# A change to a kernel

A Trainium2 kernel in raw Bass. Each change is traced through the code before it is run; then its result is given, and at the end why.

## The inputs

The reference program's inputs, by name, type and shape:

~~~text
x: float32 [8, 512, 256]
ctx_768: float32 [8, 1024, 192]
L0_xattn_w_q: float32 [256, 1024]
L0_xattn_w_kv: float32 [192, 2048]
L0_xattn_w_out: float32 [1024, 256]
L0_xattn_b_out: float32 [256]
L0_ffn_Wr: float32 [256, 8]
L0_ffn_br: float32 [8]
L0_ffn_W1: float32 [8, 256, 256]
L0_ffn_b1: float32 [8, 256]
L0_ffn_W2: float32 [8, 256, 256]
L0_ffn_b2: float32 [8, 256]
L1_xattn_q_w: float32 [256, 256]
L1_xattn_q_b: float32 [256]
L1_xattn_k_w: float32 [256, 192]
L1_xattn_k_b: float32 [256]
L1_xattn_v_w: float32 [256, 192]
L1_xattn_v_b: float32 [256]
L1_xattn_o_w: float32 [256, 256]
L1_xattn_o_b: float32 [256]
L1_ffn_W_in: float32 [256, 1024]
L1_ffn_b_in: float32 [1024]
L1_ffn_W_out: float32 [1024, 256]
L1_ffn_b_out: float32 [256]
~~~

## The kernel

This version passes the check below. Parts that the changes do not touch are left out, as marked.

~~~python
from contextlib import ExitStack
import concourse.bass as bass
from concourse import mybir
F32 = mybir.dt.float32
F32R = mybir.dt.float32r
I32 = mybir.dt.int32
U32 = mybir.dt.uint32
ALU = mybir.AluOpType
ACT = mybir.ActivationFunctionType
AX = mybir.AxisListType
P = 128
B, NQ, D = 8, 512, 256
# ... lines 13 to 15 left out
KT = NK // P
# ... lines 17 to 19 left out
NP = H0 // 2
# ... lines 21 to 27 left out
QD = 32
# ... lines 29 to 36 left out
class Pair:
    def __init__(self, b, p, half, parity):
        self.g = b * NP + p
        self.p = p
        self.set = parity
        self.loads = b * (NP // 2) + half + 1
def pair(b, p):
# ... lines 44 to 49 stand in the diff
    dve.wait_ge(s_ln, before + 4)
    nc.vector.memset(veps, 0.0).then_inc(s_ln, 1)
    for qt in range(QT):
        nc.vector.bn_aggr(mv[:, qt, :], stats[:, qt, :]).then_inc(s_ln, 1)
    dve.wait_ge(s_ln, before + 9)
    nc.vector.tensor_scalar(veps, mv[:, :, 1], EPS, None, ALU.add).then_inc(s_ln, 1)
def scale_rows(nc, dve, xb, mv, rstd, xn, s_rstd, count, s_done):
    dve.wait_ge(s_rstd, count)
    for qt in range(QT):
        nc.vector.tensor_scalar(xn[:, qt, :], xb[qt], mv[:, qt, 0:1], rstd[:, qt:qt + 1],
                                ALU.subtract, ALU.mult).then_inc(s_done, 1)
def normalise_rows(nc, dve, xb, stats, mv, veps, rstd, xn, s_ln, s_rstd, b, count):
    row_statistics(nc, dve, xb, stats, mv, veps[:], s_ln, 14 * b)
    scale_rows(nc, dve, xb, mv, rstd, xn, s_rstd, count, s_ln)
def first_attention(nc, ident, ident_r, ones, mhalf, d, wk_parts, ctx_parts, x_next):
    with ExitStack() as ctx:
# ... lines 66 to 82 left out
        stats = sb("stats", [P, QT, 6])
        mv = sb("mv", [P, QT, 2])
        veps = sb("veps", [P, QT])
        rstd = sb("rstd", [P, QT])
        xn = sb("xn", [P, QT, D])
# ... lines 88 to 113 left out
        s_wh = sem("weights_high")
# ... lines 115 to 118 left out
        s_cs = sem("ctx_parts_stored")
        s_xin = sem("x_in")
# ... lines 121 to 126 left out
        s_ln = sem("ln_steps")
        s_rstd = sem("rstd")
        s_bias = sem("bias_added")
        s_tr = sem("transposed")
        s_xnT = sem("xnT_ready")
        s_vps = sem("v_projected")
        s_va = sem("v_kept_by_act")
        s_vd = sem("v_kept_by_dve")
        s_kq = sem("kq_projected")
        s_hi = sem("kq_split_hi")
        s_lo = sem("kq_split_lo")
# ... lines 138 to 168 left out
        def _(sp):
# ... lines 170 to 173 left out
            def load_w(pr, col):
                u = pr.set
                sp.dma_start(wq[:, u], d["wq"][bass.ds(col, 1)].rearrange("a (c k) n -> k (a c) n", k=P)
                             ).then_inc(s_w[u], 16)
                sp.dma_start(wk[:, u, :, :].bitcast(F32),
                             wk_parts[bass.ds(col, 1), :, :, :].rearrange("a p c n -> p (a c) n")
                             ).then_inc(s_w[u], 16)
# ... lines 181 to 183 left out
            def stack(nx, loading=None):
                u = nx.set
                heads = (slice(0, HD0), slice(HD0, P))
                def move(dst, src):
# ... lines 188 to 193 stand in the diff
                for hd in range(2):
                    move(q_hl[heads[0], u, hd, :], qz[heads[hd], hd, :])
                    move(q_hm[heads[0], u, hd, :], qz[heads[hd], hd, :])
                sp.wait_ge(s_lo, 3 * nx.g + 2)
                for hd in range(2):
                    move(q_hl[heads[1], u, hd, :], ql_n[heads[hd], :])
                sp.wait_ge(s_hi, 3 * nx.g + 3)
                for hd in range(2):
                    move(k_hh[heads[0], u, hd, :], kh_n[heads[hd], :])
                    move(k_hh[heads[1], u, hd, :], kh_n[heads[hd], :])
                sp.wait_ge(s_lo, 3 * nx.g + 3)
                for hd in range(2):
                    move(k_lm[heads[0], u, hd, :], kl_n[heads[hd], :])
            def load_context(b):
                sp.dma_start(ctx_raw[:, 0, :], d["ctxT"][bass.ds(b, 1), 0:P, :].rearrange("a k n -> k (a n)")
                             ).then_inc(s_ctx, 16)
                sp.dma_start(ctx_raw[0:DC1, 1, :],
                             d["ctxT"][bass.ds(b, 1), P:DC, :].rearrange("a k n -> k (a n)")
                             ).then_inc(s_ctx, 16)
# ... lines 213 to 215 left out
            def batch(b, first, last):
                if not last:
                    sp.wait_ge(s_cl, 2 * (b + 1))
                    sp.dma_start(x_in[:], x_view[:, bass.ds((b + 1) * QT, QT), :]).then_inc(s_xin, 16)
                sp.wait_ge(s_cl, 2 * (b + 1))
                for c, part in enumerate((ctx_high, ctx_low, ctx_tail)):
                    sp.dma_start(ctx_parts[bass.ds(b, 1), :, c, :].rearrange("a p k -> p (a k)"),
                                 part[:].bitcast(F32)).then_inc(s_cs, 16)
                sp.wait_ge(s_va, KT // 2 * (b + 1))
# ... lines 225 to 248 stand in the diff
            sp.dma_start(raw_k[:, 0, :].rearrange("p (a n) -> p a n", a=NP),
                         d["wk"][:, 0:P, :].rearrange("a k n -> k a n")).then_inc(s_raw, 16)
            sp.dma_start(raw_k[0:DC1, 1, :].rearrange("p (a n) -> p a n", a=NP),
# ... lines 252 to 254 left out
            sp.wait_ge(s_wh, 6)
# ... lines 256 to 259 left out
                             pieces_k[:, c, :].bitcast(F32).rearrange("p (a n) -> p a n", a=NP)
                             ).then_inc(s_ws, 16)
            sp.wait_ge(s_ws, 64)
# ... lines 263 to 270 stand in the diff
            batch(B - 1, False, True)
            store(B - 1)
            sp.wait_ge(s_xs, 16 * B)
            sp.wait_ge(s_cs, 48 * B)
        @block.tensor
        def _(pe):
            def turn_queries(b):
                pe.wait_ge(s_ln, 14 * (b + 1))
                for c in range(DCH):
                    for qt in range(QT):
                        mm = pe.transpose(ps_m[:, c, qt * P:(qt + 1) * P], xn[:, qt, c * P:(c + 1) * P],
                                          ident[:])
                mm.then_inc(s_tr, 1)
            def project_k(pr):
                u = pr.set
                for n in range(2):
                    keys = slice(n * 512, (n + 1) * 512)
                    for context, piece, rows in ctx_weights:
                        mm = pe.matmul(ps_m[:, n, :], wk[0:rows, u, piece, :], context[:, keys],
                                       start=(piece == 0 and context is ctx_weights[0][0]), stop=(piece == 3))
                    mm.then_inc(s_kq, 1)
            def project_q(pr):
# ... lines 293 to 297 left out
                pe.matmul(ps_x[:], wq[:, u, 1, :], xnT[:, 1, :], start=False, stop=True).then_inc(s_kq, 1)
            def max_scores(pr, c):
                hd, qt, n = c // (MS // 2), c // 2 % QT, c % 2
                if c == 0:
                    pe.wait_ge(s_lo, 3 * pr.g + 3)
                elif c >= 2:
# ... lines 304 to 306 left out
            def max_rows(pr):
# ... lines 308 to 310 left out
                if isinstance(pr.g, int) and pr.g == 0:
                    pe.wait_ge(s_lo, 2)
                elif not (isinstance(pr.g, int) and pr.g == 1):
# ... lines 314 to 318 left out
            def scores(pr, t, among=None):
# ... lines 320 to 328 left out
                if among is not None:
# ... lines 330 to 343 left out
            def denominators(pr, nx, nn):
                if nn is not None:
                    pe.wait_ge(s_lo, 3 * nn.g + 2)
                elif nx is not None:
# ... lines 348 to 355 left out
            def attend(pr, nx, nn, turned=None):
                todo = [(nx, c) for c in range(MS)] if nx is not None else []
                def maxima(count):
                    for _ in range(min(count, len(todo))):
                        max_scores(*todo.pop(0))
# ... lines 361 to 372 stand in the diff
                pe.wait_ge(s_vp[pr.set], 16 * pr.loads)
                pe.wait_ge(s_oraw, pr.g)
                probs_v(pr, 0)
                probs_v(pr, 1)
                maxima(2)
                for t in (3, 4, 5):
                    scores(pr, t, among())
                    maxima(1)
                probs_v(pr, 2)
                probs_v(pr, 3)
                maxima(2)
                scores(pr, 6, among())
                maxima(1)
                assert not todo
# ... lines 387 to 395 stand in the diff
                    project_k(nn)
                probs_v(pr, KT - 2)
                probs_v(pr, KT - 1)
                denominators(pr, nx, nn)
            def project_v(b, t):
                if t >= 2:
                    pe.wait_ge(s_va if t % 2 == 0 else s_vd, KT // 2 * b + t // 2)
                for n in range(2):
                    cols = slice(n * 512, (n + 1) * 512)
                    for context, piece, rows in ctx_weights:
                        mm = pe.matmul(ps_t[t % 2][:, n, :], context[:, t * P:(t + 1) * P], wv[0:rows, piece, cols],
                                       start=(piece == 0 and context is ctx_weights[0][0]), stop=(piece == 3))
                mm.then_inc(s_vps, 1)
            def project_out(b):
                pe.wait_ge(s_ot, NP * (b + 1))
                for qt in range(QT):
                    for hp in range(NP):
                        mm = pe.matmul(out_banks[qt][:, 0:D], oT[:, hp, qt * P:(qt + 1) * P],
                                       wout[:, hp, :], start=(hp == 0), stop=(hp == NP - 1))
# ... lines 415 to 427 stand in the diff
                else:
                    attend(pair(b, NP - 2), pair(b, NP - 1), pair(b + 1, 0), turned=b + 1)
                    attend(pair(b, NP - 1), pair(b + 1, 0), pair(b + 1, 1))
                    for t in range(KT):
# ... lines 432 to 448 stand in the diff
                    max_scores(first, c)
            max_rows(first)
            project_q(pair(0, 1))
# ... lines 452 to 457 stand in the diff
        @block.scalar
        def _(act):
            def exps(pr, t):
# ... lines 461 to 465 left out
            def split_high_k(nx):
                act.wait_ge(s_kq, 3 * nx.g + 3)
                nc.scalar.copy(kh_n[:], ps_m[:].rearrange("p a n -> p (a n)")).then_inc(s_hi, 1)
            def split_high_q(nx):
                act.wait_ge(s_kq, 3 * nx.g + 1)
                if not (isinstance(nx.g, int) and nx.g == 0):
                    act.wait_ge(s_stk, STACKS * nx.g)
                for hd in range(2):
                    rows = slice(hd * HD0, (hd + 1) * HD0)
                    nc.scalar.copy(qz[rows, hd, :], ps_x[rows, :]).then_inc(s_hi, 1)
# ... lines 476 to 483 left out
            def split_context_high(b, c):
                act.wait_ge(s_ctx, 32 * (b + 1))
                if c == 0:
                    out, whole = ctx_high[:], ctx_raw[:, 0, :]
                else:
                    out, whole = ctx_tail[0:DC1, :], ctx_raw[0:DC1, 1, :]
                nc.scalar.copy(out, whole).then_inc(s_ch, 1)
# ... lines 491 to 506 stand in the diff
                keep_o(pr)
            def keep_turned(b):
                act.wait_ge(s_tr, b + 1)
                nc.scalar.copy(xnT[:], ps_m[:]).then_inc(s_xnT, 1)
            def keep_v(b, t):
# ... lines 512 to 522 stand in the diff
                else:
                    attend(pair(b, NP - 2), pair(b, NP - 1), pair(b + 1, 0), turned=b + 1)
                    attend(pair(b, NP - 1), pair(b + 1, 0), pair(b + 1, 1))
                    act.wait_ge(s_vp[0], 16 * (NP // 2) * (b + 1))
# ... lines 527 to 537 left out
            for c in range(2):
                split_context_high(0, c)
            act.wait_ge(s_raw, 64)
            for whole, high, second, _low in split_tasks():
                nc.scalar.copy(high, whole).then_inc(s_wh, 1)
                if second is not None:
                    nc.scalar.copy(second, whole).then_inc(s_wh, 1)
            keep_turned(0)
# ... lines 546 to 557 left out
            with act.Fori(0, B - 1) as b:
# ... lines 559 to 561 left out
        def _(dve):
            rows = [x_in[:, qt, :] for qt in range(QT)]
            first_rows = [x_res[:, qt, :] for qt in range(QT)]
            def split_context_low(b, c):
                dve.wait_ge(s_ch, 2 * b + c + 1)
                if c == 0:
                    low, whole, high = ctx_low[:], ctx_raw[:, 0, :], ctx_high[:]
                else:
                    low, whole, high = ctx_tail[DC1:P, :], ctx_raw[0:DC1, 1, :], ctx_tail[0:DC1, :]
                nc.vector.tensor_tensor(low, whole, high, ALU.subtract).then_inc(s_cl, 1)
            def split_low(nx):
                for hd in range(2):
                    dve.wait_ge(s_hi, 3 * nx.g + 1 + hd)
                    rows = slice(hd * HD0, (hd + 1) * HD0)
                    nc.vector.tensor_tensor(ql_n[rows, :], ps_x[rows, :], qz[rows, hd, :],
                                            ALU.subtract).then_inc(s_lo, 1)
                dve.wait_ge(s_hi, 3 * nx.g + 3)
                nc.vector.tensor_tensor(kl_n[:], ps_m[:].rearrange("p a n -> p (a n)"), kh_n[:],
                                        ALU.subtract).then_inc(s_lo, 1)
# ... lines 581 to 588 left out
                nc.vector.tensor_reduce(mcol[:, :, HD0:HD0 + 2], mhalves[:], AX.X, ALU.max).then_inc(s_mcol, 1)
            def invert(pr, qt):
                if qt == 0:
                    dve.wait_ge(s_den, pr.g + 3)
# ... lines 593 to 601 stand in the diff
                if nx is not None:
# ... lines 603 to 617 stand in the diff
                dve.wait_ge(s_vps, KT * b + t + 1)
# ... lines 619 to 632 stand in the diff
                else:
                    attend(pair(b, NP - 3), pair(b, NP - 1), pair(b + 1, 0), split=b + 1)
                    attend(pair(b, NP - 2), pair(b + 1, 0), pair(b + 1, 1))
                    dve.wait_ge(s_vp[0], 16 * (NP // 2) * (b + 1))
# ... lines 637 to 640 left out
                if not last:
# ... lines 642 to 649 left out
            normalise_rows(nc, dve, first_rows, stats, mv, veps, rstd, xn, s_ln, s_rstd, 0, 1)
            for c in range(2):
                split_context_low(0, c)
            for n, (whole, high, _second, low) in enumerate(split_tasks()):
                dve.wait_ge(s_wh, n // 2 * 3 + n % 2 + 1)
# ... lines 655 to 665 left out
            with dve.Fori(0, B - 1) as b:
# ... lines 667 to 669 left out
        def _(pool):
# ... lines 671 to 674 left out
            def rstd_of(b):
                pool.wait_ge(s_ln, 14 * b + 10)
                nc.gpsimd.tensor_tensor(rstd[:], veps[:], mhalf[:, 0:QT], ALU.pow).then_inc(s_rstd, 1)
# ... lines 678 to 680 left out
                                        ALU.add).then_inc(s_bias, 1)
            def normalise(pr):
                pool.wait_ge(s_rec, QT * (pr.g + 1))
                pool.wait_ge(s_oraw, pr.g + 1)
# ... lines 685 to 695 stand in the diff
                    else:
                        pool.wait_ge(s_acc, (KT - 1) * (g + 1) + t - 1)
# ... lines 698 to 704 stand in the diff
                        normalise(pair_in_loop(b, h, u - 1))
                add_probs(b * NP + NP - 1)
                normalise(pair(b, NP - 2))
                normalise(pair(b, NP - 1))
# ... lines 709 to 711 left out
            rstd_of(0)
            pool.wait_ge(s_const, 32)
            with pool.Fori(0, B - 1) as b:
                batch(b, False)
            batch(B - 1, True)
def experts(nc, x_sb, ident, mhalf, d, x_before):
    with ExitStack() as ctx:
# ... lines 719 to 737 left out
        stats = sb("stats", [P, QT, 6])
        mv = sb("mv", [P, QT, 2])
        veps = sb("veps", [P, QT])
        rstd = sb("rstd", [P, QT])
        xn = sb("xn", [P, QT, D])
# ... lines 743 to 760 left out
        s_ln = sem("ln_steps")
        s_rstd = sem("rstd")
        s_tr = sem("transposed")
        s_xnT = sem("xnT_ready")
# ... lines 765 to 772 left out
        def _(sp):
# ... lines 774 to 784 left out
            with sp.Fori(0, B // 2) as i:
# ... lines 786 to 800 left out
        def _(pe):
# ... lines 802 to 810 left out
            def turn_rows(b):
                pe.wait_ge(s_ln, 14 * (b + 1))
                pe.wait_ge(s_xnT, b)
                for c in range(DCH):
                    for qt in range(QT):
                        mm = pe.transpose(ps_tr[:, c, qt * P:(qt + 1) * P], xn[:, qt, c * P:(c + 1) * P], ident[:])
                mm.then_inc(s_tr, 1)
            def two_batches(i, last):
                for u in range(2):
                    b = 2 * i + u
                    pe.wait_ge(s_xnT, b + 1)
# ... lines 822 to 831 left out
                    if not (last and u):
# ... lines 833 to 843 left out
            with pe.Fori(0, B // 2 - 1) as i:
# ... lines 845 to 847 left out
        def _(act):
            def keep_turned(b):
                act.wait_ge(s_tr, b + 1)
                nc.scalar.copy(xnT[:, :, bass.ds(b * NQ, NQ)], ps_tr[:]).then_inc(s_xnT, 1)
            def two_batches(i, last):
                for u in range(2):
# ... lines 854 to 861 left out
                    if not (last and u):
                        keep_turned(b + 1)
            keep_turned(0)
            with act.Fori(0, B // 2 - 1) as i:
# ... lines 866 to 868 left out
        def _(dve):
# ... lines 870 to 887 left out
            def normalise_batch(b):
                xb = [x_sb[:, bass.ds(b * QT + qt, 1), :].rearrange("p a f -> p (a f)") for qt in range(QT)]
                dve.wait_ge(s_tr, b)
                normalise_rows(nc, dve, xb, stats, mv, veps, rstd, xn, s_ln, s_rstd, b, b + 1)
# ... lines 892 to 902 left out
            with dve.Fori(0, B - 1) as b:
# ... lines 904 to 907 left out
        def _(pool):
            pool.wait_ge(s_rt, 3)
            nc.gpsimd.tensor_tensor(rs8[:], ve8[:], mhalf[0:B, 0:1], ALU.pow).then_inc(s_rp, 1)
            def rstd_of(b):
                pool.wait_ge(s_ln, 14 * b + 10)
                nc.gpsimd.tensor_tensor(rstd[:], veps[:], mhalf[:, 0:QT], ALU.pow).then_inc(s_rstd, 1)
            def two_batches(i, last):
                for u in range(2):
                    b = 2 * i + u
                    if not (last and u):
                        rstd_of(b + 1)
                    pool.wait_ge(s_w[u], 128 * (i + 1))
                    pool.wait_ge(s_ln, 14 * (b + 1))
# ... lines 921 to 929 left out
            rstd_of(0)
            with pool.Fori(0, B // 2 - 1) as i:
                two_batches(i, False)
            two_batches(B // 2 - 1, True)
def second_attention(nc, x_sb, ident, ident_r, mhalf, d, ctx_parts, x_dram, spare, s_win, s_xs):
    with ExitStack() as ctx:
# ... lines 936 to 954 left out
        stats = sb("stats", [P, QT, 6])
        mv = sb("mv", [P, QT, 2])
        veps = sb("veps", [P, QT])
        rstd = sb("rstd", [P, QT])
        xn = spare[:, 0:QT, :]
# ... lines 960 to 982 left out
        s_wh = sem("weights_high")
        s_wl = sem("weights_low")
        s_ctx = sem("ctx_loaded")
        s_ln = sem("ln_steps")
        s_rstd = sem("rstd")
        s_bias = sem("bias_added")
        s_tr = sem("transposed")
        s_xnT = sem("xnT_ready")
        s_vps = sem("v_projected")
        s_vk = sem("v_kept")
        s_kq = sem("vq_projected")
        s_hi = sem("vq_split_hi")
        s_lo = sem("vq_split_lo")
# ... lines 996 to 1031 left out
        def _(sp):
# ... lines 1033 to 1040 left out
            def spread(G, u):
                sp.wait_ge(s_hi, 3 * G + 3)
                for h in range(GH):
                    rows = slice(QD * h, QD * (h + 1))
                    sp.dma_start(qz[rows, u, h, :].bitcast(F32), qh[rows, u, :].bitcast(F32)).then_inc(s_qz, 16)
            def stack(G, n, u, first=False):
                if first:
                    sp.wait_ge(s_lo, 3 * G + 3)
                else:
                    sp.wait_ge(s_mkept, 2 * G)
                for h in range(GH):
                    rows = slice(QD * h, QD * (h + 1))
                    for dst, src in ((0, vh), (1, vh), (2, vl)):
                        sp.dma_start(vs[QD * dst:QD * (dst + 1), u, h, :].bitcast(F32),
                                     src[rows, u, :].bitcast(F32)).then_inc(s_st[u], 16)
                    for dst, src in ((0, qh), (1, ql), (2, qh)):
                        sp.dma_start(qs[QD * dst:QD * (dst + 1), u, h, :].bitcast(F32),
                                     src[rows, u, :].bitcast(F32)).then_inc(s_st[u], 16)
            def load_context(b):
                for c, part in enumerate((ctx_high, ctx_low, ctx_tail)):
                    sp.dma_start(part[:].bitcast(F32),
                                 ctx_parts[bass.ds(b, 1), :, c, :].rearrange("a p k -> p (a k)")
                                 ).then_inc(s_ctx, 16)
            def batch(b, left):
                G = NG * b
                spread(G + 2, 0)
                stack(G + 2, 2, 0)
                if left:
                    sp.wait_ge(s_kq, 3 * (G + 3) + 2)
                    load_context(b + 1)
                spread(G + 3, 1)
                stack(G + 3, 3, 1)
                if left:
                    spread(G + 4, 0)
                    stack(G + 4, 0, 0)
                    spread(G + 5, 1)
                    stack(G + 5, 1, 1)
                else:
                    sp.wait_ge(s_kq, 3 * NG * B)
# ... lines 1080 to 1083 left out
            load_context(0)
            sp.wait_ge(s_fill, FILLS)
            spread(0, 0)
            stack(0, 0, 0, first=True)
            spread(1, 1)
            stack(1, 1, 1, first=True)
            with sp.Fori(0, B - 2) as b:
# ... lines 1091 to 1094 left out
        def _(pe):
            def turn_queries(b, c):
                pe.wait_ge(s_ln, 14 * (b + 1))
                for qt in range(QT):
                    mm = pe.transpose(ps_x[:, qt * P:(qt + 1) * P], xn[:, qt, c * P:(c + 1) * P], ident[:])
                mm.then_inc(s_tr, 1)
            def project(G, n, c, between=None):
                if c > 0:
                    pe.wait_ge(s_lo, 3 * G + c)
                if c < 2:
                    keys = slice(c * 512, (c + 1) * 512)
                    for step, (context, piece, rows) in enumerate(ctx_weights):
                        mm = pe.matmul(ps_x[:], wvp[0:rows, piece, n, :], context[:, keys],
# ... lines 1108 to 1110 left out
                    mm.then_inc(s_kq, 1)
                else:
# ... lines 1113 to 1115 left out
                    pe.matmul(ps_x[:], wqp[:, 1, n, :], xnT[:, 1, :], start=False, stop=True).then_inc(s_kq, 1)
# ... lines 1117 to 1147 left out
            def attend(b, n, left):
                G, u = NG * b + n, n % 2
                todo = list(range(CMB)) if n < NG - 1 or left else []
                def maxima(count):
                    for _ in range(min(count, len(todo))):
                        max_scores(G + 1, (n + 1) % 2, todo.pop(0))
                ahead = n < NG - 2 or left
                maxima(2)
                pe.wait_ge(s_st[u], STACK * (2 * b + n // 2 + 1))
                for t in range(KT):
                    odd = t in (1, 3, 5)
                    if odd:
                        maxima(1)
                    scores(G, u, t, 0)
                    maxima(1)
                    scores(G, u, t, 1)
                    if t < KT - 1:
                        maxima(1)
                    if t == 1:
                        pe.wait_ge(s_oraw, G)
                    if t >= 1:
                        probs_v(G, n, t - 1)
                        if t < KT - 1:
                            maxima(1)
                    if ahead and n == 2 and t in (0, 2):
                        if t == 2:
                            pe.wait_ge(s_lo, 3 * (G + 2) + 1)
                        turn_queries(b + 1, t // 2)
                    if odd:
                        if ahead:
                            if n == 2 and t < 5:
                                pe.wait_ge(s_xnT, DCH * (b + 1) + t // 2 + 1)
                                pe.wait_ge(s_ctx, 48 * (b + 2))
                            project(G + 2, (n + 2) % NG, t // 2, maxima)
                        else:
                            maxima(1)
                        maxima(1)
                assert not todo
                if n < NG - 1 or left:
                    if ahead:
                        pe.wait_ge(s_lo, 3 * (G + 3))
                    max_rows(G + 1, (n + 1) % 2)
                probs_v(G, n, KT - 1)
            def project_v(b, t):
# ... lines 1192 to 1194 left out
                for step, (context, piece, rows) in enumerate(ctx_weights):
                    mm = pe.matmul(o, context[:, t * P:(t + 1) * P], wv[0:rows, piece, :],
# ... lines 1197 to 1204 left out
            def batch(b, left):
                pe.wait_ge(s_vk, KT * (b + 1))
                for n in range(NG):
                    attend(b, n, left)
# ... lines 1209 to 1224 left out
            for c in range(DCH):
                if c:
                    pe.wait_ge(s_xnT, c)
                turn_queries(0, c)
            pe.wait_ge(s_xnT, DCH)
# ... lines 1230 to 1235 left out
            for t in range(KT):
# ... lines 1237 to 1239 left out
                if t in (1, 3, 5):
                    pe.wait_ge(s_lo, 3 + t // 2)
                    project(1, 1, t // 2)
            pe.wait_ge(s_lo, 6)
# ... lines 1244 to 1246 left out
            with pe.Fori(0, B - 2) as b:
# ... lines 1248 to 1251 left out
        def _(act):
# ... lines 1253 to 1257 left out
            def split_high(G, n, c):
                u = n % 2
                act.wait_ge(s_kq, 3 * G + c + 1)
# ... lines 1261 to 1263 left out
            def keep_turned(b, c):
                act.wait_ge(s_tr, DCH * b + c + 1)
                nc.scalar.copy(xnT[:, c, :].rearrange("p (j r) -> p r j", j=JQ),
                               ps_x[:].rearrange("p (r j) -> p r j", j=JQ)).then_inc(s_xnT, 1)
# ... lines 1268 to 1273 left out
            def attend(b, n, left):
                G, u = NG * b + n, n % 2
                ahead = n < NG - 2 or left
                if ahead:
                    act.wait_ge(s_st[u], STACK * (2 * b + n // 2 + 1))
                for t in range(KT):
                    exps(G, t, 0)
                    exps(G, t, 1)
                    if ahead and n == 2 and t in (0, 2):
                        keep_turned(b + 1, t // 2)
                    if ahead and t in (1, 3, 5):
                        split_high(G + 2, (n + 2) % NG, t // 2)
                if n < NG - 1 or left:
                    keep_max_rows(G + 1, (n + 1) % 2)
            def batch(b, left):
                for n in range(NG):
                    attend(b, n, left)
# ... lines 1291 to 1293 left out
            for whole, high, second, _low in split_tasks():
                nc.scalar.copy(high, whole).then_inc(s_wh, 1)
                if second is not None:
                    nc.scalar.copy(second, whole).then_inc(s_wh, 1)
            for c in range(DCH):
                keep_turned(0, c)
# ... lines 1300 to 1310 left out
            with act.Fori(0, B - 2) as b:
# ... lines 1312 to 1315 left out
        def _(dve):
            def rows_of(b):
                return [x_sb[:, bass.ds(b * QT + qt, 1), :].rearrange("p a f -> p (a f)") for qt in range(QT)]
            def split_low(G, n, c):
# ... lines 1320 to 1323 left out
                nc.vector.scalar_tensor_tensor(low, ps_x[:], (bvp if c < 2 else bqp)[:, n:n + 1], high,
                                               ALU.add, ALU.subtract).then_inc(s_lo, 1)
# ... lines 1326 to 1346 left out
            def attend(b, n, left):
                G, u = NG * b + n, n % 2
                ahead = n < NG - 2 or left
                if n < NG - 1 or left:
                    for c in range(CMB):
                        if c == 2 and n > 0:
                            keep_o(G - 1)
                        if c == 5 and n > 0:
                            divide(G - 1, n - 1)
                        if ahead and c in LOWS:
                            if c == LOWS[0]:
                                dve.wait_ge(s_st[u], STACK * (2 * b + n // 2 + 1))
                            split_low(G + 2, (n + 2) % NG, LOWS.index(c))
                        take_max(G + 1, (n + 1) % 2, c)
                    combine(G + 1, (n + 1) % 2)
                elif n > 0:
                    keep_o(G - 1)
                    divide(G - 1, n - 1)
# ... lines 1365 to 1369 left out
            def normalise_batch(b):
                normalise_rows(nc, dve, rows_of(b), stats, mv, veps, rstd, xn, s_ln, s_rstd, b, b + 1)
            def batch(b, left):
                for n in range(NG):
                    attend(b, n, left)
                keep_o(NG * b + NG - 1)
                divide(NG * b + NG - 1, NG - 1)
                if left:
                    for t in range(KT):
                        keep_v(b + 1, t)
                        if left == 2 and t == 3:
                            dve.wait_ge(s_tr, DCH * (b + 2))
# ... lines 1382 to 1389 left out
            for n, (whole, high, _second, low) in enumerate(split_tasks()):
                dve.wait_ge(s_wh, n // 2 * 3 + n % 2 + 1)
# ... lines 1392 to 1402 left out
            dve.wait_ge(s_tr, DCH)
            normalise_batch(1)
            with dve.Fori(0, B - 2) as b:
# ... lines 1406 to 1409 left out
        def _(pool):
# ... lines 1411 to 1421 left out
            with pool.Fori(0, B) as b:
                pool.wait_ge(s_ln, 14 * b + 10)
                nc.gpsimd.tensor_tensor(rstd[:], veps[:], mhalf[:, 0:QT], ALU.pow).then_inc(s_rstd, 1)
                pool.wait_ge(s_ln, 14 * b + 14)
# ... lines 1426 to 1428 left out
def round_clipped(nc, dve, out, in_, scale, least, most, sem, before):
    nc.vector.tensor_scalar(out, in_, scale, least, ALU.mult, ALU.max).then_inc(sem, 1)
    dve.wait_ge(sem, before + 1)
    nc.vector.tensor_scalar(out, out, most, MAGIC, ALU.min, ALU.add).then_inc(sem, 1)
    dve.wait_ge(sem, before + 2)
    nc.vector.tensor_scalar(out, out, MAGIC, None, ALU.subtract).then_inc(sem, 1)
def quantised_layer(nc, ident, ones, mhalf, d, x_dram, out, spare, s_win, s_xs):
    x_view = x_dram.rearrange("(t p) f -> p t f", p=P)
    out_view = out.rearrange("(t p) f -> p t f", p=P)
    with ExitStack() as ctx:
        def sb(name, shape, dt=F32, to=ctx):
            return to.enter_context(nc.sbuf_tensor("f_" + name, shape, dt))
# ... lines 1441 to 1461 left out
        def psum(name, shape, to=ctx):
            return to.enter_context(nc.psum_tensor("f_" + name, shape, F32))
# ... lines 1464 to 1481 left out
        def whole_amax(block, key, cols, steps, turned):
            part, row, low, every, scale, inv = amax[key]
            @block.tensor
            def _(pe):
                pe.wait_ge(steps, 1)
                pe.transpose(ps_a[0:1, 0:P], part[:], ident[:]).then_inc(turned, 1)
                pe.wait_ge(steps, 3)
                pe.matmul(ps_a[:, P:P + 1], ones[0:1, :], low[:], start=True, stop=True).then_inc(turned, 1)
            @block.vector
            def _(dve):
                nc.vector.tensor_reduce(part[:], cols[:], AX.X, ALU.max).then_inc(steps, 1)
                dve.wait_ge(turned, 1)
# ... lines 1494 to 1496 left out
                dve.wait_ge(turned, 2)
# ... lines 1498 to 1507 left out
        with ExitStack() as ab:
            win = sb("win", [P, DCH, FF], F32R, to=ab)
            xnT = sb("xnT", [P, DCH, B * NQ], to=ab)
            with ExitStack() as a:
                xt = hid[:, 0:2, :].rearrange("p a (t f) -> p (a t) f", f=D)
                xn = sb("xn", [P, 2, QT, D], to=a)
                stats = sb("stats", [P, 2, QT, 6], to=a)
                mv = sb("mv", [P, 2, QT, 2], to=a)
                veps = sb("veps", [P, 2, QT], to=a)
                rstd = sb("rstd", [P, 2, QT], to=a)
# ... lines 1518 to 1524 left out
                s_ln = sem("ln_steps")
                s_rstd = sem("rstd")
                s_xn = sem("xn_ready")
                s_xm = sem("x_max")
                s_tr = sem("transposed")
                s_xnT = sem("xnT_ready")
                with nc.Block() as block:
# ... lines 1532 to 1546 left out
                    def _(pe):
# ... lines 1548 to 1555 left out
                        with pe.Fori(0, B // 2) as i:
                            for u in range(2):
                                b = 2 * i + u
                                pe.wait_ge(s_xn, QT * (b + 1))
                                pe.wait_ge(s_xnT, b)
                                for c in range(DCH):
                                    for qt in range(QT):
                                        mm = pe.transpose(ps_tr[:, c, qt * P:(qt + 1) * P],
                                                          xn[:, u, qt, c * P:(c + 1) * P], ident[:])
                                mm.then_inc(s_tr, 1)
                    @block.scalar
                    def _(act):
# ... lines 1568 to 1570 left out
                        with act.Fori(0, B) as b:
                            act.wait_ge(s_tr, b + 1)
                            nc.scalar.copy(xnT[:, :, bass.ds(b * NQ, NQ)], ps_tr[:]).then_inc(s_xnT, 1)
                    @block.vector
                    def _(dve):
# ... lines 1576 to 1578 left out
                        def statistics(b, u):
                            row_statistics(nc, dve, rows_of(b), stats[:, u], mv[:, u], veps[:, u, :], s_ln, 10 * b)
                        def normalise(b, u):
                            if not (isinstance(b, int) and b < 2):
                                dve.wait_ge(s_tr, b - 1)
                            scale_rows(nc, dve, rows_of(b), mv[:, u], rstd[:, u, :], xn[:, u], s_rstd, b + 1, s_xn)
                            dve.wait_ge(s_xn, QT * (b + 1))
                            nc.vector.tensor_reduce(x_max[:, bass.ds(b, 1)], xn[:, u], AX.XY, ALU.max,
# ... lines 1587 to 1594 left out
                        with dve.Fori(0, B // 2 - 1) as i:
# ... lines 1596 to 1601 left out
                    def _(pool):
                        with pool.Fori(0, B // 2) as i:
                            for u in range(2):
                                b = 2 * i + u
                                pool.wait_ge(s_ln, 10 * b + 10)
                                nc.gpsimd.tensor_tensor(rstd[:, u, :], veps[:, u, :], mhalf[:, 0:QT], ALU.pow
                                                        ).then_inc(s_rstd, 1)
# ... lines 1609 to 1622 left out
            with nc.Block() as block:
                @block.vector
                def _(dve):
# ... lines 1626 to 1648 left out
                    with dve.Fori(0, B // 2 - 1) as i:
# ... lines 1650 to 1837 left out
def build(nc, d, out):
    with ExitStack() as ctx:
        def sb(name, shape, to=ctx, dt=F32):
            return to.enter_context(nc.sbuf_tensor(name, shape, dt))
# ... lines 1842 to 1864 left out
def layouts(x, ctx_768, L0_xattn_w_q, L0_xattn_w_kv, L0_xattn_w_out, L0_xattn_b_out,
# ... lines 1866 to 1870 left out
    rows = lambda v: c(np.broadcast_to(v, (P, v.shape[-1])))
# ... lines 1872 to 1916 left out
~~~

## The check

Each version is built for the chip and then run in the instruction-level simulator with its race detector on. The run must end, and the outputs must be finite and agree with the reference within bounds. A version can fail by a data race, a semaphore race, a deadlock, NaN or inf, wrong values, a read of memory that it has not written, or a refusal by the build. The simulator fills memory that was never written with NaN and refuses most reads of bytes that still belong to an earlier tile.

## Change 1, to the kernel above

~~~diff
--- before.py
+++ after.py
@@ -44,6 +44,8 @@
     return Pair(b, p, p // 2, p % 2)
 def pair_in_loop(b, h, u):
     return Pair(b, 2 * h + 1 + u, h + (u + 1) // 2, (1 + u) % 2)
+def pair_in_six(b, h, u):
+    return Pair(b, 2 * h + u, h + u // 2, u % 2)
 def row_statistics(nc, dve, xb, stats, mv, veps, s_ln, before):
     for qt in range(QT):
         nc.vector.bn_stats(stats[:, qt, :], xb[qt]).then_inc(s_ln, 1)
@@ -188,6 +190,8 @@
                     sp.dma_start(dst.bitcast(F32), src.bitcast(F32)).then_inc(s_stk, 16)
                 if not (isinstance(nx.g, int) and nx.g < 2):
                     sp.wait_ge(s_qk, KT * nx.g - KT)
+                elif loading is not None:
+                    sp.wait_ge(s_kq, 3 * loading.g - 3)
                 if loading is not None:
                     load_w(loading, loading.p)
                 sp.wait_ge(s_hi, 3 * nx.g + 2)
@@ -225,24 +229,24 @@
                 sp.wait_ge(s_vd, KT // 2 * (b + 1))
                 sp.dma_start(v_pair[:, 0], v_all[:, :, 0:P]).then_inc(s_vp[0], 16)
                 load_values(pair(b, 1))
+                stack(pair(b, 1), pair(b, 2))
                 if not first:
                     store(b - 1)
                     sp.wait_ge(s_xs, 16 * b)
                 sp.dma_start(x_res[:], x_view[:, bass.ds(b * QT, QT), :]).then_inc(s_xres, 16)
-                if not last:
-                    sp.wait_ge(s_ln, 14 * (b + 2))
-                    load_context(b + 1)
                 with sp.Fori(0, NP // 2 - 2) as h:
                     for v in range(2):
                         stack(pair_in_loop(b, h, v + 1), pair_in_loop(b, h, v + 2))
                         load_values(pair_in_loop(b, h, v + 1))
                 stack(pair(b, NP - 2), pair(b, NP - 1))
                 load_values(pair(b, NP - 2))
+                if not last:
+                    sp.wait_ge(s_ln, 14 * (b + 2))
+                    load_context(b + 1)
                 stack(pair(b, NP - 1), None if last else pair(b + 1, 0))
                 load_values(pair(b, NP - 1))
                 if not last:
                     stack(pair(b + 1, 0), pair(b + 1, 1))
-                    stack(pair(b + 1, 1), pair(b + 1, 2))
             load_context(0)
             sp.dma_start(raw_v[:, 0, :], d["wv"][0:P, :]).then_inc(s_raw, 16)
             sp.dma_start(raw_v[0:DC1, 1, :], d["wv"][P:DC, :]).then_inc(s_raw, 16)
@@ -263,8 +267,6 @@
             load_w(pair(0, 0), 0)
             load_w(pair(0, 1), 1)
             stack(pair(0, 0))
-            load_w(pair(0, 2), 2)
-            stack(pair(0, 1))
             batch(0, True, False)
             with sp.Fori(1, B - 1) as b:
                 batch(b, False, False)
@@ -361,12 +363,7 @@
                 def among():
                     return todo.pop(0) if todo else None
                 scores(pr, 0)
-                if turned is not None:
-                    pe.wait_ge(s_lo, 3 * nx.g + 3)
-                    turn_queries(turned)
                 scores(pr, 1)
-                if turned is not None:
-                    pe.wait_ge(s_xnT, turned + 1)
                 maxima(2)
                 scores(pr, 2, among())
                 maxima(1)
@@ -387,9 +384,13 @@
                 scores(pr, 7)
                 if nx is not None:
                     max_rows(nx)
+                if turned is not None:
+                    turn_queries(turned)
                 probs_v(pr, 4)
                 probs_v(pr, 5)
                 if nn is not None:
+                    if turned is not None:
+                        pe.wait_ge(s_xnT, turned + 1)
                     project_q(nn)
                     if turned is not None:
                         pe.wait_ge(s_cl, 2 * (turned + 1))
@@ -415,13 +416,9 @@
                     mm.then_inc(s_out, 1)
                 pe.wait_ge(s_x, QT * (b + 1))
             def batch(b, last):
-                pe.wait_ge(s_va, KT // 2 * (b + 1))
-                pe.wait_ge(s_vd, KT // 2 * (b + 1))
-                attend(pair(b, 0), pair(b, 1), pair(b, 2))
-                with pe.Fori(0, NP // 2 - 2) as h:
+                with pe.Fori(0, NP // 2 - 1) as h:
                     for u in range(2):
-                        attend(pair_in_loop(b, h, u), pair_in_loop(b, h, u + 1), pair_in_loop(b, h, u + 2))
-                attend(pair(b, NP - 3), pair(b, NP - 2), pair(b, NP - 1))
+                        attend(pair_in_six(b, h, u), pair_in_six(b, h, u + 1), pair_in_six(b, h, u + 2))
                 if last:
                     attend(pair(b, NP - 2), pair(b, NP - 1), None)
                     attend(pair(b, NP - 1), None, None)
@@ -432,17 +429,20 @@
                         project_v(b + 1, t)
                     pe.wait_ge(s_lo, 3 * NP * (b + 1) + 6)
                 project_out(b)
+                if not last:
+                    pe.wait_ge(s_va, KT // 2 * (b + 2))
+                    pe.wait_ge(s_vd, KT // 2 * (b + 2))
             pe.sem_inc(s_pv, KT)
             pe.sem_inc(s_den, 2)
             pe.wait_ge(s_id, 1)
             turn_queries(0)
-            pe.wait_ge(s_xnT, 1)
             pe.wait_ge(s_cl, 2)
             pe.wait_ge(s_wl, 2)
             first = pair(0, 0)
             for t in range(KT):
                 project_v(0, t)
                 if t == KT // 2 - 1:
+                    pe.wait_ge(s_xnT, 1)
                     project_q(first)
                     project_k(first)
                 for c in FIRST_MAXIMA.get(t, []):
@@ -452,6 +452,8 @@
             project_k(pair(0, 1))
             pe.wait_ge(s_const, 32)
             pe.wait_ge(s_sel, 4)
+            pe.wait_ge(s_va, KT // 2)
+            pe.wait_ge(s_vd, KT // 2)
             with pe.Fori(0, B - 1) as b:
                 batch(b, False)
             batch(B - 1, True)
@@ -491,16 +493,15 @@
             def attend(pr, nx, nn, turned=None):
                 for t in range(KT):
                     exps(pr, t)
-                    if turned is not None:
-                        if t == 0:
-                            keep_turned(turned)
-                        if t in (2, 4):
-                            if t == 2:
-                                act.wait_ge(s_kq, 3 * NP * turned)
-                                act.wait_ge(s_cs, 48 * turned)
-                            split_context_high(turned, t // 4)
+                    if turned is not None and t in (4, 6):
+                        if t == 4:
+                            act.wait_ge(s_kq, 3 * NP * turned)
+                            act.wait_ge(s_cs, 48 * turned)
+                        split_context_high(turned, t // 6)
                 if nx is not None:
                     keep_max_rows(nx)
+                if turned is not None:
+                    keep_turned(turned)
                 if nn is not None:
                     split_high_q(nn)
                     split_high_k(nn)
@@ -512,11 +513,9 @@
                 act.wait_ge(s_vps, KT * b + t + 1)
                 nc.scalar.copy(v_all[:, t, :], ps_t[0][:].rearrange("p a n -> p (a n)")).then_inc(s_va, 1)
             def batch(b, last):
-                attend(pair(b, 0), pair(b, 1), pair(b, 2))
-                with act.Fori(0, NP // 2 - 2) as h:
+                with act.Fori(0, NP // 2 - 1) as h:
                     for u in range(2):
-                        attend(pair_in_loop(b, h, u), pair_in_loop(b, h, u + 1), pair_in_loop(b, h, u + 2))
-                attend(pair(b, NP - 3), pair(b, NP - 2), pair(b, NP - 1))
+                        attend(pair_in_six(b, h, u), pair_in_six(b, h, u + 1), pair_in_six(b, h, u + 2))
                 if last:
                     attend(pair(b, NP - 2), pair(b, NP - 1), None)
                     attend(pair(b, NP - 1), None, None)
@@ -593,9 +592,7 @@
                     dve.wait_ge(s_ot, pr.g)
                 cols = slice(qt * P, (qt + 1) * P)
                 nc.vector.reciprocal(recip[:, cols], ps_x[:, cols]).then_inc(s_rec, 1)
-            def attend(before, nx, nn, split=None, normalised=None):
-                if normalised is not None:
-                    row_statistics(nc, dve, rows, stats, mv, veps[:], s_ln, 14 * normalised)
+            def attend(before, nx, nn, split=None, measured=None, scaled=None):
                 if before is not None:
                     invert(before, 0)
                     invert(before, 1)
@@ -603,15 +600,19 @@
                     for c in range(MS):
                         if before is not None and c in (4, 12):
                             invert(before, 2 if c == 4 else 3)
-                        if split is not None and c in (6, 12):
-                            split_context_low(split, c // 12)
                         take_max(nx, c)
                     join_max(nx)
                 elif before is not None:
                     invert(before, 2)
                     invert(before, 3)
-                if normalised is not None:
-                    scale_rows(nc, dve, rows, mv, rstd, xn, s_rstd, normalised + 1, s_ln)
+                if split is not None:
+                    split_context_low(split, 0)
+                    split_context_low(split, 1)
+                if measured is not None:
+                    dve.wait_ge(s_xin, 16 * measured)
+                    row_statistics(nc, dve, rows, stats, mv, veps[:], s_ln, 14 * measured)
+                if scaled is not None:
+                    scale_rows(nc, dve, rows, mv, rstd, xn, s_rstd, scaled + 1, s_ln)
                 if nn is not None:
                     split_low(nn)
             def keep_v(b, t):
@@ -619,14 +620,11 @@
                 nc.vector.tensor_copy(v_all[:, t, :], ps_t[1][:].rearrange("p a n -> p (a n)")
                                       ).then_inc(s_vd, 1)
             def batch(b, last):
-                if not last:
-                    dve.wait_ge(s_tr, b + 1)
-                    dve.wait_ge(s_xin, 16 * (b + 1))
-                attend(None, pair(b, 1), pair(b, 2), normalised=None if last else b + 1)
+                attend(None, pair(b, 1), pair(b, 2), measured=None if last else b + 1)
                 with dve.Fori(0, NP // 2 - 2) as h:
                     for u in range(2):
                         attend(pair_in_loop(b, h, u - 1), pair_in_loop(b, h, u + 1), pair_in_loop(b, h, u + 2))
-                attend(pair(b, NP - 4), pair(b, NP - 2), pair(b, NP - 1))
+                attend(pair(b, NP - 4), pair(b, NP - 2), pair(b, NP - 1), scaled=None if last else b + 1)
                 if last:
                     attend(pair(b, NP - 3), pair(b, NP - 1), None)
                     attend(pair(b, NP - 2), None, None)
@@ -685,11 +683,9 @@
                 nc.gpsimd.tensor_tensor(oT[:, pr.p, :] if isinstance(pr.p, int) else
                                         oT[:, bass.ds(pr.p, 1), :].rearrange("p a n -> p (a n)"),
                                         o_raw[:], recip[:], ALU.mult).then_inc(s_ot, 1)
-            def add_probs(g, normalised=None):
+            def add_probs(g):
                 acc = prob_sum[:]
                 for t in range(1, KT):
-                    if t == 3 and normalised is not None:
-                        rstd_of(normalised)
                     pool.wait_ge(s_exp, KT * g + t + 1)
                     if t == 1:
                         pool.wait_ge(s_den, g + 2)
@@ -698,7 +694,9 @@
                     nc.gpsimd.tensor_tensor(acc, prob[:, (t - 1) % RING] if t == 1 else acc,
                                             prob[:, t % RING], ALU.add).then_inc(s_acc, 1)
             def batch(b, last):
-                add_probs(b * NP, None if last else b + 1)
+                add_probs(b * NP)
+                if not last:
+                    rstd_of(b + 1)
                 with pool.Fori(0, NP // 2 - 1) as h:
                     for u in range(2):
                         add_probs(b * NP + 2 * h + 1 + u)
~~~

### Trace

1. The hunks, in order.
 - `pair_in_six(b, h, u)`: new index helper, p = 2h+u, half h+u//2, parity u%2.
 - SP `stack`: new `elif loading is not None` wait on `s_kq` for integer g < 2.
 - SP `batch`: `stack(pair(b, 1), pair(b, 2))` moves from the end of the previous batch to after `load_values(pair(b, 1))`; `load_context(b + 1)` moves after `load_values(pair(b, NP - 2))`.
 - SP prologue: `load_w(pair(0, 2), 2)` and `stack(pair(0, 1))` removed.
 - PE `attend`: `turn_queries` (ps_m, xn) moves after `max_rows(nx)`, the `s_lo` wait goes, the `s_xnT` wait moves before `project_q(nn)`.
 - PE `batch` and prologue: six pairs in one loop; the `s_va`/`s_vd` waits move to the batch end and the prologue; the first `s_xnT` wait moves later.
 - ACT: context splits at t = 4 and 6, `keep_turned` after `keep_max_rows`, the six-pair loop.
 - DVE: statistics after `join_max` in the first attend, `scale_rows` in a later attend, context low splits after `join_max`; the `s_tr` wait goes.
 - Pool: `rstd_of(b + 1)` follows `add_probs(b * NP)`.

2. Indices. The 1024 value columns and pairs of 64-wide heads give NP = 8, with KT = 8. `Fori(0, NP // 2 - 1)` gives h = 0, 1, 2. h=0, u=0 attends p = 0, with nx 1 and nn 2 (half 1, set 0). h=1, u=1 attends 3, with nx 4 and nn 5. h=2, u=1 attends 5, with nx 6 and nn 7 (half 2 + 3//2 = 3, set 1). `pair(b, 7)` has half 3 and set 1. Pairs 6 and 7 follow explicitly. DVE still takes nx = 1, then 2 to 5, then 6, so the engines agree on the sequence.

3. First stacks. Can loading pair 2 overwrite weights of pair 0 still in use? At g = 1, `s_kq >= 3*2 - 3` = 3. Pair 0 adds one in `project_q` and two in `project_k`, so both its projections are complete. At g = 8b+1 with b ≥ 1, `s_qk >= 64b` says that every score of the earlier batches is complete; pair (b,0), the last user of weight set 0, was projected in attend(NP-2) of the previous batch. In the prologue pairs 0 and 1 are loaded, and PE projects only those two before the batch loop.

4. Can the later stack(b,1) block anything that its SP predecessors need? Before it SP waits for `s_cl`, `s_va` and `s_vd`. In batch 0 these come from the prologue; later they come from the end of the previous batch, where the project_v work follows attend(NP-1). Splitting pair (b,1) needs `s_stk` at STACKS*g, meaning stack(b,0) only, which SP issues earlier. The stack is first needed for attend(b,1), or at the earliest in attend(b,0), which follows project_v. No cycle appears. Shared `s_stk`: stack g starts its moves after `s_hi` 3g+2, and ACT gave that only after waiting for all earlier stacks. The DMA page of the Trainium skill warns about mixed completions of two DMAs on one count; the full earlier count has arrived here.

5. ps_m in the moved transpose. The removed `s_lo 3*nx.g+3` reappears at `max_scores(nx, 0)`, which runs earlier in the same attend through `maxima(2)`. The body of `max_scores` and its destination are left out. If it uses ps_m, could `turn_queries` overwrite scores that DVE still reads? `project_k(nn)` writes ps_m after the same `max_rows(nx)` in every attend, so the question concerns the left-out wait in `max_rows`. That operation consumes the joined maxima in `mcol`, signalled by `s_mcol` after all `take_max` reads; the line itself is not visible. On the way out, `project_k(nn)` follows `s_xnT` turned+1, so ACT has read ps_m first.

6. ACT against PE there. ACT runs exps 0 to 7, `keep_max_rows`, `keep_turned`, `split_high_q`. PE runs `max_rows`, `turn_queries`, probs_v 4 and 5, the `s_xnT` wait, `project_q`. Each PE producer precedes the ACT consumer and no wait points backwards. The old xnT was last read by project_q of (b,7), in attend 5; the turn is in attend 6.

7. xn without the `s_tr` wait. Could scale_rows(b+1) overwrite xn before turn_queries(b) reads it? PE transposes b, then projects q of (b,0), raising `s_kq`. ACT waits for that and raises `s_hi`; DVE waits for it in `split_low`. The scaling is in DVE's attend with nx = 6, many instructions later. The Trainium skill's TensorE page says that MATMULs complete in program order, and its transpose is a MATMUL, so this chain orders the WAR.

8. Statistics. With measured = b+1, `s_xin >= 16(b+1)`: batch b issues the (b+1)-th x_in load. Counting from 14(b+1): four bn_stats, memset to +5, four aggregates to +9, the EPS add to +10. Pool waits for exactly +10, and scale_rows waits for `s_rstd` b+2 before adding the last four. At b = 0 the counts are 18, 23, 24, 28; at b = 6 they end at 112. veps reuse is covered because DVE previously waited for the Pool result; rstd reuse is covered by Pool's +10 wait. x_in is reloaded after `s_cl 2(b+2)`, and those DVE splits follow the scaling in the next attend.

9. Does Pool blocked in `rstd_of` close a cycle? By then Pool has done all seven additions of pair (b,0). DVE needs the sixteen maxima of (b,1), issued within PE attend(b,0), and the x_in load, issued before SP's `s_va` wait. Neither needs Pool's next pair. Exps of pair (b,1) may stall, but DVE's statistics do not wait for them.

10. Context. SP waits for `s_ln 14(b+2)` before stack(b,7). That count needs DVE's attend with nx = 6, fed by stack(b,5), which SP has already issued, and by rstd. ACT splits in attend 6 at t = 4 (index 4//6 = 0) and t = 6 (index 1), after `s_kq 24(b+1)`, `s_cs` and `s_ctx`. `s_kq` 24(b+1) was reached in attend 5. DVE splits low after all maxima and both inverts, so PE's scores 6 and Pool's normalise(5) are not held by it. `project_k` waits for `s_cl`, raised before DVE enters `split_low`. ctx_raw is rewritten after DVE scaled b+1, which follows batch b's low splits, themselves behind ACT's high splits.

11. The `s_va`/`s_vd` waits. Before batch 0 PE needs 4; at the end of batch b it needs 4(b+2), which is what keep_v of batch b+1 reaches. They still stand before the first scores. In the prologue the delayed `s_xnT` wait lets project_v 0 to 3 run first; those write ps_t only. ACT reaches `keep_turned(0)` in its prologue, and PE's project_q(first) waits for it.

12. Weighing. Every dropped wait has a replacement in the order of the engines, and every moved producer still precedes its consumer. The riskiest access is the moved `turn_queries` write to ps_m. `max_rows(nx)` before it and the `s_xnT` wait before `project_q(nn)` close it, subject to the left-out body of `max_rows`. The forecast is a pass, with residual risk in the omitted prologue lines.

Verdict before the run: it passes the check (chance of passing: 86 in 100).

### Result

The version failed with a data race.

~~~text
RaceCondition: Single-core race (core 0)
READ(a0_wv) without proper synchronization with prior op WRITE(a0_wv) which is Activation instruction #10, but this READ is only synchronized with Activation instructions through #9.
Prior Instruction I-2620 : ACT TensorCopy out=[dt.float32r@a0_wv_set+264192:[[4096, 64], [1, 1024]]] in=[dt.float32@a0_oT_set+1024:[[4096, 64], [1, 1024]]]  update:S[a0_weights_high]++1
Current Instruction I-825 :  PE Matmult out=[dt.float32@a0_t0_set:[[1024, 128], [1, 512]]] in=[dt.float32r@a0_wv_set+2048:[[4096, 128], [1, 512]], dt.float32r@a0_ctx_tail_set:[[1024, 128], [1, 128]]] start_tensor_calc=False stop_tensor_calc=False tile_size=(128, 128) tile_position=(0, 0) 
~~~

## Trying a fix

PE instruction I-825 reads `a0_wv` (the matmul with `ctx_tail`, so `project_v`) while unordered after ACT #10, the copy raising `weights_high`; PE knows ACT only through #9. DVE's lows wait for `s_wh` at `n // 2 * 3 + n % 2 + 1`, so `s_wl` 2 vouches for two copies. The third, the `second` copy into partitions 64 to 127 of `wv`, has no low behind it. Before the change `pe.wait_ge(s_xnT, 1)` covered it, since ACT runs `keep_turned(0)` after all copies; moving that wait behind four `project_v` calls set off the race. Here PE can wait for ACT's copies itself. Count 3 orders this read; count 6 also covers later copies, whose `raw_k` sources likely share space with something written after `s_vps`.

~~~diff
--- before.py
+++ after.py
@@ -439,4 +439,5 @@
             pe.wait_ge(s_cl, 2)
             pe.wait_ge(s_wl, 2)
+            pe.wait_ge(s_wh, 6)
             first = pair(0, 0)
             for t in range(KT):
~~~

`s_wh` reaches 6 only after all ACT weight copies, including #10, so every `project_v` read of `wv` is ordered. SP already waits for that same 6, and ACT's copies come before `keep_turned(0)`, so no new cycle appears. The wait for `s_xnT` stays late, as the change intends. The remaining risk is a second race that this early one hid, in `ps_m` or a shared buffer behind left-out lines; a pass is more likely. Chance of passing: 80 in 100.

The patched version passed the check.

The run confirms that the added wait for `s_wh` removes the race; the patched version was not run on a chip. It cures the fault but adds more order than the reported read needs: count 3 covers the `second` copy. Count 6 also holds the first `project_v` calls behind ACT's later three copies. The reason given for 6, space shared with `raw_k`, guessed at left-out lines. The `s_xnT` wait stays late.

## Why change 1 failed

The deciding rule, stated in the Trainium skill's overview, is that engines synchronise only through semaphores; a count vouches for an engine's work only up to the increment it reaches. Before the change the early wait for `s_xnT`, raised behind ACT's copies in program order, protected these reads. A chip could therefore read stale weights; timing might hide it, and no chip run shows it (not run).

The trace in hindsight. Step 11 went wrong. It visited the moved wait but closed it with "those write ps_t only". It examined the writes and never the operands `wv[0:rows, piece, cols]`, nor what else `s_xnT` had guaranteed. The printed DVE line `dve.wait_ge(s_wh, n // 2 * 3 + n % 2 + 1)` stops at 2 for the second task, which shows the gap of one increment.

Step 12's "Every dropped wait has a replacement in the order of the engines" fails for the same reason, and its riskiest access, the `turn_queries` write to ps_m, was not the one that failed. The counts in steps 8 and 10 hold: `s_ln` 18, 23, 24 and 28 for the first measured batch and 112 for the last, and `s_kq` 24(b+1) reached by projecting pair 7. The patched version showed no second fault.

To carry over. When a wait moves past reads or writes on its engine, list the earlier accesses on the signalling engine that conflict with them and that the wait ordered by program position, and recount whether the remaining semaphores reach the last of them.
